# A change to a kernel

A Trainium2 kernel in Tile. Each change is traced through the code before it is run; then its result is given, and at the end why.

## The inputs

From the reference program:

~~~python
kernel_name = 'mk_cond_seq_d1_seqx_r2_a43de0'
~~~

The reference program's inputs, by name, type and shape:

~~~text
x: float32 [16, 512, 512]
cond_1024: float32 [16, 512]
mask_BxSxSx11_ik0: int32 [16, 512, 512, 11]
L0_cond_W_self: float32 [512, 1024]
L0_cond_b_self: float32 [512]
L0_cond_w_bias: float32 [11]
L0_cond_b_bias: float32 []
L0_cond_Wq: float32 [2, 512, 512]
L0_cond_bq: float32 [2, 512]
L0_cond_Wk: float32 [2, 512, 512]
L0_cond_bk: float32 [2, 512]
L0_cond_Wout: float32 [2, 16, 32, 512]
L0_cond_bout: float32 [2, 512]
~~~

## The kernel

This version passes the check below.

~~~python
from contextlib import ExitStack
import concourse.bass as bass
import concourse.tile as tile
from concourse import mybir
from concourse._compat import with_exitstack
F32 = mybir.dt.float32
I32 = mybir.dt.int32
AF = mybir.ActivationFunctionType
ALU = mybir.AluOpType
AX = mybir.AxisListType
P = 128
NEG = -9000000000000000.0
@with_exitstack
def gat_kernel(
    ctx: ExitStack,
    tc: tile.TileContext,
    xT,
    xn,
    xkvT,
    qT,
    adj,
    wsT,
    b_self,
    b_row,
    w_bias,
    b_bias,
    wq,
    bq,
    wkT,
    bk,
    woT,
    bout,
    out,
):
    nc = tc.nc
    B, F, N = xT.shape
    NG, L = adj.shape[3], adj.shape[4]
    H, DH = 16, 32
    C = F // P
    HL = P // DH
    NT = N // P
    BM = B * NG
    S = 2 * NG
    W = H * S
    R = P // 2
    SCALE = float(1.0 / DH**0.5)
    PSUM = bass.MemoryType.PSUM
    DRAM = bass.MemoryType.DRAM
    const = ctx.enter_context(tc.tile_pool(name="const", bufs=1))
    dram = ctx.enter_context(tc.tile_pool(name="dram", bufs=1, space=DRAM))
    load = ctx.enter_context(tc.tile_pool(name="load", bufs=2))
    sfp = ctx.enter_context(tc.tile_pool(name="sfp", bufs=3))
    msk = ctx.enter_context(tc.tile_pool(name="msk", bufs=2))
    ps_s = ctx.enter_context(tc.tile_pool(name="ps_s", bufs=2, space=PSUM))
    ps_acc = ctx.enter_context(tc.tile_pool(name="ps_acc", bufs=4, space=PSUM))
    ws_v = const.tile([P, C, F], F32, name="ws_v")
    qw = const.tile([P, C, B], F32, name="qw")
    bo = const.tile([P, C], F32, name="bo")
    wb_sb = const.tile([P, L], F32, name="wb_sb")
    bb_sb = const.tile([P, 1], F32, name="bb_sb")
    kvn = const.tile([P, C, BM], F32, name="kvn")
    g0 = const.tile([P, C, W], F32, name="g0")
    zero = const.tile([32, P], F32, name="zero")
    cq_d = dram.tile([B, H, 2, NG], F32, name="cq_d")
    vw_d = dram.tile([2, BM, F], F32, name="vw_d")
    bd_d = dram.tile([B, 32, HL, 2, C, DH], F32, name="bd_d")
    g_d = dram.tile([C * C, P, B - 2, W // C], F32, name="g_d")
    g1_d = dram.tile([C * C, P, W // C], F32, name="g1_d")
    nz_d = dram.tile([B, N], F32, name="nz_d")
    xs, xns, rss, adjs, nzs, sfs, cqs, gs, vds = {}, {}, {}, {}, {}, {}, {}, {}, {}
    adds, fulls, wts, outs, held, sf_ps, conds, prods = {}, {}, {}, [], [None], {}, {}, {}
    def load_x(b):
        xs[b] = load.tile([P, C, N], F32, tag="x", name=f"x{b}", bufs=4)
        nc.sync.dma_start(xs[b], xT[b].rearrange("(c p) n -> p c n", p=P))
    def load_xn(b, h):
        t = xns[b, h] = load.tile([P, 2, F], F32, tag="xn", name=f"xn{b}_{h}")
        nc.sync.dma_start(t, xn[b].rearrange("(p j) f -> p j f", j=4)[:, 2 * h : 2 * h + 2])
    def load_adj(b, h):
        t = adjs[b, h] = load.tile([P, 2, S * L], I32, tag="adj", name=f"adj{b}_{h}", bufs=3)
        nc.sync.dma_start(
            t, adj[b, h * 2 * P : (h + 1) * 2 * P].rearrange("(t p) d m l -> p t (d m l)", p=P)
        )
    def load_cq(b):
        cqs[b] = load.tile([P, H // 2, S], F32, tag="cq", name=f"cq{b}")
        for a in range(2):
            nc.sync.dma_start(
                cqs[b][bass.ts(a, R)].rearrange("p h m -> p (h m)"),
                cq_d[b : b + 1, bass.ts(a, H // 2)].rearrange("b h d m -> b (h d m)").partition_broadcast(R),
            )
    def load_keys(b):
        gs[b] = gp.tile([P, C, W], F32, tag="g", name=f"g{b}")
        src = g1_d if b == 1 else g_d[:, :, b - 2]
        nc.sync.dma_start(gs[b].rearrange("p c (a w) -> p (c a) w", a=C), src.rearrange("x p w -> p x w"))
    def load_values(b):
        vds[b] = gp.tile([P, HL, 2, C, DH], F32, tag="vd", name=f"vd{b}", bufs=1)
        for q in range(4):
            nc.sync.dma_start(vds[b][bass.ts(q, 32)], bd_d[b])
    bb = bd_d.rearrange("b r e i c g -> b r e i (c g)")
    def clear_blocks(zero):
        for e in range(HL):
            for i in range(2):
                j = (e * S) // 32 + i
                lo, hi = max(e * S, 32 * j) - 32 * j, min(e * S + S, 32 * j + 32) - 32 * j
                for a, z in ((0, lo), (hi, 32)):
                    if a < z:
                        nc.sync.dma_start(
                            bb[:, a:z, e, i].rearrange("b r w -> r b w"),
                            zero[: z - a].unsqueeze(1).to_broadcast([z - a, B, P]),
                        )
    def blocks():
        vv = vw_d.rearrange("d (b m) (e w) -> d b m e w", m=NG, e=HL)
        for e in range(HL):
            for i in range(2):
                j = (e * S) // 32 + i
                for d in range(2):
                    lo = max(e * S + d * NG, 32 * j)
                    hi = min(e * S + (d + 1) * NG, 32 * j + 32)
                    if lo < hi:
                        m, r = lo - e * S - d * NG, lo - 32 * j
                        nc.sync.dma_start(bb[:, r : r + hi - lo, e, i], vv[d, :, m : m + hi - lo, e])
    def row_sum(b, j):
        if j == 0:
            rss[b] = msk.tile([P, 4], F32, tag="rs", name=f"rs{b}")
        t = xns[b, j // 2]
        nc.scalar.activation(t[:, j % 2], t[:, j % 2], AF.Identity, accum_out=rss[b][:, j : j + 1])
    def row_mask(b, queue=nc.sync):
        t = msk.tile([P, 4], F32, tag="nz4", name=f"nz4_{b}")
        nc.vector.tensor_scalar(t, rss[b], 0.0, None, ALU.not_equal)
        queue.dma_start(nz_d[b].rearrange("(p j) -> p j", j=4), t)
    def load_nz(b, queue=nc.sync):
        nzs[b] = load.tile([P, N], F32, tag="nz", name=f"nz{b}")
        queue.dma_start(nzs[b], nz_d[b : b + 1].partition_broadcast(P))
    def row_sums(b):
        t = rss[b] = load.tile([P, 2, F], F32, tag="xn", name=f"rx{b}")[:, 0]
        nc.gpsimd.tensor_add(t, xs[b][:, 0], xs[b][:, 1])
        for k in range(2, C):
            nc.gpsimd.tensor_add(t, t, xs[b][:, k])
    def row_flags(b):
        ps = ps_acc.tile([P, 512], F32, tag="acc", name=f"ps_nz{b}")
        nc.tensor.matmul(ps[:, :N], ones, rss[b], start=True, stop=True)
        nzs[b] = load.tile([P, N], F32, tag="nz", name=f"nz{b}")
        nc.vector.tensor_scalar(nzs[b], ps[:, :N], 0.0, None, ALU.not_equal)
    def self_feat(b, f, h, parts=((0, range(C)), (1, range(C)))):
        lo, hi = max(NG, h * N // 2), (h + 1) * N // 2
        for i, ks in parts:
            if (i, ks[0]) == (0, 0):
                if (f, h) == (0, 0):
                    sfs[b] = sfp.tile([P, C, N], F32, tag="sf", name=f"sf{b}")
                    nc.scalar.copy(sfs[b][:, :, :NG], kvn[:, :, bass.ts(b, NG)])
                held[0] = ps_acc.tile([P, 512], F32, tag="acc", name=f"ps_sf{b}_{f}{h}")
            for k in ks:
                for a in range(2):
                    nc.tensor.matmul(
                        held[0][bass.ts(a, R), i * N // 2 : i * N // 2 + hi - lo],
                        ws_v[:, k, bass.ds((2 * f + i) * P + a * R, R)], xs[b][:, k, lo:hi],
                        start=(k == 0), stop=(k == C - 1),
                    )
            if (i, ks[-1]) == (1, C - 1):
                sf_ps[b, f, h] = held[0]
    def self_copy(b, f, h):
        lo, hi = max(NG, h * N // 2), (h + 1) * N // 2
        ps = sf_ps.pop((b, f, h))
        for i in range(2):
            nc.vector.scalar_tensor_tensor(
                sfs[b][:, 2 * f + i, lo:hi], nzs[b][:, lo:hi], qw[:, 2 * f + i, b : b + 1],
                ps[:, i * N // 2 : i * N // 2 + hi - lo], ALU.mult, ALU.add,
            )
    def mask_mul(b, h):
        a = adjs[b, h]
        p = prods[b, h] = msk.tile([P, 2 * S, L], F32, tag="prod", name=f"prod{b}_{h}", bufs=1)
        nc.scalar.copy(p.rearrange("p m l -> p (m l)"), a.rearrange("p t m -> p (t m)"))
        nc.gpsimd.tensor_mul(p, p, wb_sb.unsqueeze(1).to_broadcast([P, 2 * S, L]))
    def mask_count(b, h):
        a = adjs.pop((b, h))
        cond = conds[b, h] = msk.tile([P, 2 * S], F32, tag="cond", name=f"cond{b}_{h}")
        nc.vector.tensor_reduce(cond, a.rearrange("p t (m l) -> p (t m) l", l=L), AX.X, ALU.add)
        nc.vector.tensor_scalar(cond, cond, 0.0, NEG, ALU.is_le, ALU.mult)
    def mask_add(b, h):
        nm = 2 * S
        lb = msk.tile([P, nm], F32, tag="lb", name=f"lb{b}_{h}")
        nc.vector.tensor_reduce(lb, prods.pop((b, h)), AX.X, ALU.add)
        add = msk.tile([P, nm], F32, tag="add", name=f"add{b}_{h}")
        nc.vector.scalar_tensor_tensor(add, conds.pop((b, h)), bb_sb, lb, ALU.add, ALU.add)
        both = adds[b, h] = msk.tile([P, 2, 2, S], F32, tag="both", name=f"both{b}_{h}")
        for a in range(2):
            for g in range(2):
                nc.scalar.copy(
                    both[bass.ts(a, R), :, g], add[bass.ts(g, R)].rearrange("p (t m) -> p t m", t=2)
                )
    def full_add(b, nt):
        f = fulls[b, nt] = msk.tile([P, H * S], F32, tag="full", name=f"full{b}_{nt}").rearrange(
            "p (g h m) -> p g h m", g=2, m=S
        )
        shape = [P, 2, H // 2, S]
        nc.gpsimd.tensor_add(
            f, cqs[b].unsqueeze(1).to_broadcast(shape),
            adds[b, nt // 2][:, nt % 2].unsqueeze(2).to_broadcast(shape),
        )
    def scores(b, nt, g, ps):
        keys = gs[b].rearrange("p c (a w) -> p c a w", a=2)
        for k in range(C):
            for a in range(2):
                nc.tensor.matmul(
                    ps[bass.ts(a, R), g, : W // 2], sfs[b][:, k, bass.ds(nt * P + g * R, R)], keys[:, k, a],
                    start=(k == 0), stop=(k == C - 1),
                )
    full = [P, 2, H, NG]
    def weigh(b, nt, ps):
        pw = ps[:, :, : W // 2]
        p4 = pw.rearrange("p a (h m) -> p a h m", m=NG)
        nc.vector.tensor_add(pw, pw, fulls.pop((b, nt)).rearrange("p g h m -> p g (h m)"))
        mx = soft.tile([P, 2, H], F32, tag="mx", name=f"mx{b}_{nt}")
        nc.vector.tensor_reduce(mx, p4, AX.X, ALU.max)
        s = soft.tile(full, F32, tag="s", name=f"s{b}_{nt}", bufs=3)
        nc.vector.tensor_sub(s, p4, mx.unsqueeze(3).to_broadcast(full))
        return s
    def expo(s):
        sw = s.rearrange("p a h m -> p (a h m)")
        nc.scalar.activation(sw, sw, AF.Exp)
    def weigh_half(b, nt, ps, s, a):
        pw = ps[:, a, : W // 2]
        p3 = pw.rearrange("p (h m) -> p h m", m=NG)
        f = fulls[b, nt].rearrange("p g h m -> p g (h m)")[:, a]
        nc.vector.tensor_add(pw, pw, f)
        mx = soft.tile([P, H], F32, tag="mxh", name=f"mx{b}_{nt}{a}")
        nc.vector.tensor_reduce(mx, p3, AX.X, ALU.max)
        nc.vector.tensor_sub(s[:, a], p3, mx.unsqueeze(2).to_broadcast([P, H, NG]))
        nc.scalar.activation(s[:, a], s[:, a], AF.Exp)
    def turn_half(b, nt, s, a):
        sm = soft.tile([P, H], F32, tag="smh", name=f"sm{b}_{nt}{a}")
        nc.vector.tensor_reduce(sm, s[:, a], AX.X, ALU.add)
        nc.vector.reciprocal(sm, sm)
        nc.vector.tensor_mul(s[:, a], s[:, a], sm.unsqueeze(2).to_broadcast([P, H, NG]))
        nc.vector.transpose(
            wts[b][:, nt, bass.ts(a, W // 2)], s[:, a].rearrange("p h m -> p (h m)")
        )
    def normal(b, nt, s):
        sm = soft.tile([P, 2, H], F32, tag="sm", name=f"sm{b}_{nt}")
        nc.vector.tensor_reduce(sm, s, AX.X, ALU.add)
        nc.vector.reciprocal(sm, sm)
        nc.gpsimd.tensor_mul(s, s, sm.unsqueeze(3).to_broadcast(full))
    def turn(b, nt, s):
        if nt == 0:
            wts[b] = work.tile([P, NT, W], F32, tag="wt", name=f"wt{b}")
        nc.vector.transpose(wts[b][:, nt], s.rearrange("p a h m -> p (a h m)"))
    def attend(b, n, banks, tiles=slice(0, NT)):
        wt = wts[b][:, tiles].rearrange("p t (g w) -> p (t g) w", g=2)
        for i in range(2):
            for e in range(HL):
                j = n * HL * S // 32 + e * S // 32 + i
                for q in range(4):
                    r = bass.ts(q, 32)
                    nc.tensor.matmul(
                        banks[q][bass.ts(e, DH)].rearrange("p (t n) -> p t n", n=32),
                        vds[b][r, e, i, q // 2 * 2 + n], wt[r, :, bass.ts(j, 32)],
                        start=(i == 0), stop=(i == 1),
                    )
    def nodes(t, q):
        return t.rearrange("p c (t q n) -> p (c t) q n", q=2, n=32)[:, :, q]
    def finish(b, o, ns, banks):
        for q in range(4):
            c = bass.ds(q // 2 * 2 + ns[0], len(ns))
            nc.vector.tensor_add(
                nodes(o[:, c], q % 2), banks[q].rearrange("p (a n) -> p a n", n=32),
                nodes(sfs[b][:, c], q % 2),
            )
        for n in ns:
            for k in (n, n + 2):
                nc.scalar.activation(o[:, k], o[:, k], AF.Relu, bias=bo[:, k : k + 1])
    def residual(b, c, o):
        nc.gpsimd.tensor_add(o[:, c], o[:, c], xs[b][:, c])
        outs.append((b, c, o))
    def store():
        for b, c, o in outs:
            nc.sync.dma_start(out[b, bass.ts(c, P)], o[:, c])
        outs.clear()
    with tc.tile_pool(name="setup", bufs=1) as sp:
        wq_sb = sp.tile([P, 2, C, F], F32, name="wq_sb")
        wo_sb = sp.tile([P, 2, C, F], F32, name="wo_sb")
        khT = sp.tile([P, 2 * C, BM], F32, name="khT")
        kvT = sp.tile([P, C, BM], F32, name="kvT")
        q_sb = sp.tile([P, C, B], F32, name="q_sb")
        bs_sb = sp.tile([P, C], F32, name="bs_sb")
        bk_sb = sp.tile([P, 2, C], F32, name="bk_sb")
        bq_sb = sp.tile([P, 2, C], F32, name="bq_sb")
        bo_sb = sp.tile([P, 2, C], F32, name="bo_sb")
        bqw = sp.tile([P, 2, C], F32, name="bqw")
        bqbd = sp.tile([P, 2, C, DH], F32, name="bqbd")
        ones = sp.tile([P, P], F32, name="ones")
        br_sb = sp.tile([P, F], F32, name="br_sb")
        ws_q = load.tile([P, C, F], F32, tag="x", name="ws_q", bufs=4)
        wk_sb = [sfp.tile([P, C, F], F32, tag="sf", name=f"wk{d}") for d in range(2)]
        with tc.tile_pool(name="setup_k", bufs=1) as sk, tc.manual_schedule():
            xkv = sk.tile([P, C, BM], F32, name="xkv")
            nzk = sk.tile([P, BM], F32, name="nzk")
            rsk = sk.tile([P, BM], F32, name="rsk")
            nc.vector.memset(ones, 1.0)
            nc.vector.memset(bqbd, 0.0)
            nc.gpsimd.memset(zero, 0.0)
            warm = ps_acc.tile([P, 512], F32, tag="acc", name="ps_warm")
            for _ in range(8):
                nc.tensor.matmul(warm[:, :P], ones, ones, start=True, stop=True)
            def rows(sb, src):
                nc.sync.dma_start(sb, src.rearrange("(c p) f -> p c f", p=P))
            def kv_rows(k, n):
                rows(xkv[:, k : k + n], xkvT[k * P : (k + n) * P])
                rows(ws_v[:, k : k + n], wsT[k * P : (k + n) * P])
            kv_rows(0, 1)
            kv_rows(1, 1)
            kv_rows(2, 2)
            rows(q_sb, qT)
            rows(ws_q, wsT[F:])
            nc.sync.dma_start(bs_sb, b_self)
            for d in range(2):
                rows(wk_sb[d], wkT[d])
            nc.sync.dma_start(bk_sb, bk)
            for d in range(2):
                rows(wq_sb[:, d], wq[d])
            nc.sync.dma_start(br_sb, b_row.partition_broadcast(P))
            load_x(0)
            nc.sync.dma_start(wb_sb, w_bias.partition_broadcast(P))
            load_adj(0, 0)
            nc.sync.dma_start(bq_sb, bq)
            nc.sync.dma_start(bb_sb, b_bias.partition_broadcast(P))
            nc.sync.dma_start(bo_sb, bout)
            for d in range(2):
                rows(wo_sb[:, d], woT[d])
            load_x(1)
            load_adj(0, 1)
            nc.gpsimd.tensor_add(rsk, xkv[:, 0], xkv[:, 1])
            for k in range(2, C):
                nc.gpsimd.tensor_add(rsk, rsk, xkv[:, k])
            kv_ps = [ps_acc.tile([P, 512], F32, tag="acc", name=f"ps_kv{fc}") for fc in range(C)]
            def kv_terms(fc, k):
                nc.tensor.matmul(
                    kv_ps[fc][:, :BM], ws_v[:, k, bass.ts(fc, P)], xkv[:, k],
                    start=(k == 0), stop=(k == C - 1),
                )
            for k in range(2):
                for fc in range(C):
                    kv_terms(fc, k)
            for fc in range(2):
                for k in range(2, C):
                    kv_terms(fc, k)
            ps = ps_s.tile([P, 2, 512], F32, tag="s", name="ps_q")
            for fc in range(C):
                for i in range(C):
                    nc.tensor.matmul(
                        ps[:, fc % 2, fc // 2 * B : (fc // 2 + 1) * B],
                        ws_q[:, i, bass.ts(fc, P)], q_sb[:, i],
                        start=(i == 0), stop=(i == C - 1),
                    )
            nc.vector.tensor_copy(
                qw.rearrange("p (i a) b -> p a i b", a=2),
                ps[:, :, : 2 * B].rearrange("p a (i b) -> p a i b", b=B),
            )
            ps = ps_s.tile([P, 2, 512], F32, tag="s", name="ps_nzk")
            nc.tensor.matmul(ps[:, 0, :BM], ones, rsk, start=True, stop=True)
            nc.vector.tensor_scalar(nzk, ps[:, 0, :BM], 0.0, None, ALU.not_equal)
            for fc in range(2, C):
                for k in range(2, C):
                    kv_terms(fc, k)
            for fc in range(C):
                qp = sk.tile([P, B, NG], F32, tag="qp", name=f"qp{fc}", bufs=3)
                engine = nc.gpsimd if fc % 2 else nc.vector
                engine.tensor_mul(
                    qp, nzk.rearrange("p (b m) -> p b m", m=NG),
                    qw[:, fc].unsqueeze(2).to_broadcast([P, B, NG]),
                )
                nc.vector.tensor_add(
                    kvn[:, fc], kv_ps[fc][:, :BM], qp.rearrange("p b m -> p (b m)")
                )
                nc.scalar.activation(kvT[:, fc], kvn[:, fc], AF.Identity, bias=bs_sb[:, fc : fc + 1])
            row_sums(0)
            def key_rows(d, jc):
                ps = ps_acc.tile([P, 512], F32, tag="acc", name=f"ps_k{d}{jc}")
                for k in range(C):
                    nc.tensor.matmul(
                        ps[:, :BM], wk_sb[d][:, k, bass.ts(jc, P)], kvT[:, k],
                        start=(k == 0), stop=(k == C - 1),
                    )
                nc.scalar.activation(
                    khT[:, d * C + jc], ps[:, :BM], AF.Identity, bias=bk_sb[:, d, jc : jc + 1],
                )
            def bias_terms(d, c):
                t = msk.tile([P, H * S], F32, tag="full", name=f"bqt{d}{c}")[:, :F]
                nc.vector.scalar_tensor_tensor(
                    t, wq_sb[:, d, c], 1.0, br_sb, ALU.mult, ALU.mult, accum_out=bqw[:, d, c : c + 1],
                )
            def biases():
                nc.vector.tensor_add(bqw, bqw, bq_sb)
                for hl in range(HL):
                    nc.vector.tensor_scalar(
                        bqbd[bass.ts(hl, DH), :, :, hl], bqw[bass.ts(hl, DH)], SCALE, None, ALU.mult
                    )
                nc.vector.tensor_add(bo, bo_sb[:, 0], bo_sb[:, 1])
                nc.vector.tensor_add(bo, bo, bs_sb)
        with tc.tile_pool(name="setup_g", bufs=4) as sg, tc.manual_schedule():
            def bias_scores(d):
                ps = ps_acc.tile([P, 512], F32, tag="acc", name=f"ps_c{d}")
                for c in range(C):
                    nc.tensor.matmul(
                        ps[bass.ts(c, DH), :BM], bqbd[:, d, c], khT[:, d * C + c],
                        start=True, stop=True,
                    )
                t = msk.tile([P, H * S], F32, tag="full", name=f"c{d}")[:, :BM]
                nc.scalar.copy(t, ps[:, :BM])
                for c in range(C):
                    nc.gpsimd.dma_start(
                        cq_d[:, bass.ts(c, HL), d].rearrange("b h m -> h b m"),
                        t[c * DH : c * DH + HL].rearrange("p (b m) -> p b m", m=NG),
                    )
            def values(t, ds, k):
                rows = min(P, BM - t * P)
                if k == 0:
                    held[0] = ps_acc.tile([P, 512], F32, tag="acc", name=f"ps_v{t}{ds[0]}")
                ps = held[0]
                for i, d in enumerate(ds):
                    nc.tensor.matmul(
                        ps[bass.ds(i * rows, rows)], kvT[:, k, bass.ds(t * P, rows)], wo_sb[:, d, k],
                        start=(k == 0), stop=(k == C - 1),
                    )
                if k == C - 1:
                    v = msk.tile([P, H * S], F32, tag="full", name=f"v{t}{ds[0]}")[:, :F].rearrange(
                        "p (e c g) -> p e c g", c=C, g=DH
                    )
                    nc.vector.tensor_copy(v, ps.rearrange("p (c e g) -> p e c g", c=C, g=DH))
                    for i, d in enumerate(ds):
                        nc.gpsimd.dma_start(
                            vw_d[d, bass.ds(t * P, rows)],
                            v[bass.ds(i * rows, rows)].rearrange("p e c g -> p (e c g)"),
                        )
            stages = {}
            HB = B // 2
            def keys(runs):
                pairs = [ps_s.tile([P, 2, 512], F32, tag="s", name=f"ps_g{runs[0]}{i}") for i in range(2)]
                at = 0
                for fc, hg, d, lo, hi in runs:
                    n = (hi - lo) * HB * NG
                    for hl in range(HL):
                        r = bass.ts(hl, DH)
                        nc.tensor.matmul(
                            pairs[hl // 2][:, hl % 2, at : at + n], wq_sb[r, d, hg, bass.ts(fc, P)],
                            khT[r, d * C + hg, lo * HB * NG : hi * HB * NG], start=True, stop=True,
                        )
                    at += n
                at = 0
                for fc, hg, d, lo, hi in runs:
                    n = (hi - lo) * HB * NG
                    if (fc, hg) not in stages:
                        stages[fc, hg] = sg.tile([P, B, HL, 2, NG], F32, tag="st", name=f"st{fc}{hg}")
                    st = stages[fc, hg]
                    for half in range(2):
                        to = st[:, lo * HB : hi * HB, bass.ts(half, 2), d].rearrange("p b h m -> p h b m")
                        of = pairs[half][:, :, at : at + n].rearrange("p h (b m) -> p h b m", m=NG)
                        if half == 0:
                            nc.scalar.activation(to, of, AF.Copy, scale=SCALE)
                        else:
                            nc.vector.tensor_scalar(to, of, SCALE, None, ALU.mult)
                    at += n
                    if d == 1 and hi == 2:
                        nc.sync.dma_start(
                            g0[:, fc, bass.ts(hg, W // C)], st[:, 0].rearrange("p h d m -> p (h d m)")
                        )
                        nc.sync.dma_start(g1_d[C * fc + hg], st[:, 1].rearrange("p h d m -> p (h d m)"))
                        nc.sync.dma_start(g_d[C * fc + hg], st[:, 2:])
            def self_step(b, f, h, i, k):
                self_feat(b, f, h, ((i, (k, k + 1)),))
                if (i, k) == (1, C - 2):
                    self_copy(b, f, h)
            other = [(biases, ()), (row_flags, (0,)), (bias_scores, (0,)), (bias_scores, (1,))]
            other += [(self_step, (0, 0, 0, i, k)) for i in range(2) for k in (0, 2)]
            other += [(values, (t, (d,), k)) for t in range(2) for d in range(2) for k in range(C)]
            other += [(values, (2, (0, 1), k)) for k in range(C)] + [(row_flags, (1,))]
            other += [(self_step, (0, 1, 0, i, k)) for i in range(2) for k in (0, 2)]
            halves = [(fc, hg, d, i) for fc in range(C) for hg in range(C) for d in range(2) for i in range(2)]
            bursts = []
            for n in range(0, len(halves), 3):
                runs = []
                for fc, hg, d, i in halves[n : n + 3]:
                    if runs and runs[-1][:3] == (fc, hg, d):
                        runs[-1] = (fc, hg, d, runs[-1][3], i + 1)
                    else:
                        runs.append((fc, hg, d, i, i + 1))
                bursts.append(runs)
            rest = [(d, hg) for hg in range(C) for d in range(2)]
            first = None
            done = 0
            for n, runs in enumerate(bursts):
                while rest and any(fc == 0 and (d, hg) == rest[0] for fc, hg, d, _, _ in runs):
                    key_rows(*rest.pop(0))
                    if n == 0:
                        key_rows(*rest.pop(0))
                keys(runs)
                if rest:
                    for d in range(2):
                        bias_terms(d, n)
                    continue
                first = n if first is None else first
                while done * (len(bursts) - first) < (n + 1 - first) * len(other):
                    f, args = other[done]
                    f(*args)
                    done += 1
                if n == 6:
                    mask_mul(0, 0)
                    mask_count(0, 0)
                if n == 8:
                    mask_add(0, 0)
                    load_cq(0)
                    row_sums(1)
                if n == 18:
                    full_add(0, 0)
    soft = ctx.enter_context(tc.tile_pool(name="soft", bufs=2))
    gp = ctx.enter_context(tc.tile_pool(name="gp", bufs=2))
    work = ctx.enter_context(tc.tile_pool(name="work", bufs=2))
    gs[0] = g0
    with tc.manual_schedule():
        load_keys(1)
        prev = None
        o = None
        banks = None
        for b in range(B):
            def ahead(nt):
                if nt < 2:
                    return ((b, nt, 1),)
                return ((b + 1, 0, 0), (b + 1, 1, 0)) if nt == 3 and b + 1 < B else ()
            for nt in range(NT):
                store()
                if nt == 0 and b + 2 < B:
                    load_xn(b + 2, 0)
                    load_xn(b + 2, 1)
                if nt == 1:
                    if b + 1 < B:
                        load_adj(b + 1, 0)
                        load_cq(b + 1)
                    if b == 0:
                        clear_blocks(zero)
                        blocks()
                if nt == 2:
                    load_values(b)
                    if 0 < b < B - 1:
                        load_keys(b + 1)
                    if b + 2 < B:
                        load_x(b + 2)
                    if b + 1 < B:
                        load_adj(b + 1, 1)
                if prev is not None:
                    normal(*prev)
                ps = ps_s.tile([P, 2, 512], F32, tag="s", name=f"ps_s{b}_{nt}")
                for part in ahead(nt):
                    self_feat(*part)
                if nt == 2 and b > 0:
                    banks = [ps_acc.tile([P, 512], F32, tag="acc", name=f"ps_o{b - 1}_{q}") for q in range(4)]
                    for n in range(2):
                        attend(b - 1, n, [t[:, bass.ts(n, N // 2)] for t in banks])
                    o = work.tile([P, C, N], F32, tag="o", name=f"o{b - 1}")
                    finish(b - 1, o, (0, 1), banks)
                for g in range(2):
                    scores(b, nt, g, ps)
                if nt == 0:
                    mask_mul(b, 1)
                    mask_count(b, 1)
                if nt == 1:
                    mask_add(b, 1)
                if nt == 2 and b + 1 < B:
                    mask_mul(b + 1, 0)
                    mask_count(b + 1, 0)
                if nt == 3 and b + 1 < B:
                    mask_add(b + 1, 0)
                last = b == B - 1
                for part in ahead(nt):
                    self_copy(*part)
                if nt == 3 and b + 2 < B:
                    row_mask(b + 2)
                if last and nt == NT - 1:
                    s = soft.tile(full, F32, tag="s", name=f"s{b}_{nt}", bufs=3)
                    weigh_half(b, nt, ps, s, 0)
                    turn(*prev)
                    weigh_half(b, nt, ps, s, 1)
                else:
                    s = weigh(b, nt, ps)
                    expo(s)
                    if prev is not None:
                        turn(*prev)
                if nt < NT - 1:
                    full_add(b, nt + 1)
                elif b + 1 < B:
                    full_add(b + 1, 0)
                if nt >= 2 and b > 0:
                    residual(b - 1, 2 * nt - 4, o)
                    residual(b - 1, 2 * nt - 3, o)
                if b + 2 < B:
                    if 0 < nt < 3:
                        row_sum(b + 2, 2 * nt - 2)
                        row_sum(b + 2, 2 * nt - 1)
                    if nt == 3:
                        load_nz(b + 2)
                prev = (b, nt, s)
        store()
        b = B - 1
        turn_half(*prev, 0)
        turn_half(*prev, 1)
        o = work.tile([P, C, N], F32, tag="o", name=f"o{b}")
        out_b = out[b].rearrange("(c p) n -> p c n", p=P)
        most = [ps_acc.tile([P, 512], F32, tag="acc", name=f"ps_o{b}_{q}") for q in range(4)]
        pairs = [ps_s.tile([P, 2, 512], F32, tag="s", name=f"ps_o{b}_{q}_2") for q in range(2)]
        rest = [pairs[q // 2][:, q % 2] for q in range(4)]
        parts = []
        for lo, hi, banks in ((0, NT - 1, most), (NT - 1, NT, rest)):
            width = (hi - lo) * R
            parts.append((slice(2 * lo, 2 * hi), slice(lo * P, hi * P), width, banks))
            for n in range(2):
                attend(b, n, [t[:, bass.ts(n, width)] for t in banks], slice(lo, hi))
        for ts, ns, width, banks in parts:
            for q in range(4):
                c = bass.ds(q // 2 * 2, 2)
                def of(t):
                    return t[:, c].rearrange("p c (t q n) -> p c t q n", q=2, n=32)[:, :, ts, q % 2]
                nc.vector.tensor_add(
                    of(o), banks[q][:, : 2 * width].rearrange("p (c t n) -> p c t n", c=2, n=32), of(sfs[b])
                )
            for c in range(C):
                nc.scalar.activation(o[:, c, ns], o[:, c, ns], AF.Relu, bias=bo[:, c : c + 1])
        ns = parts[0][1]
        for c in range(3):
            nc.gpsimd.tensor_add(o[:, c, ns], o[:, c, ns], xs[b][:, c, ns])
            nc.sync.dma_start(out_b[:, c, ns], o[:, c, ns])
        ns = parts[1][1]
        nc.vector.tensor_add(o[:, :, ns], o[:, :, ns], xs[b][:, :, ns])
        nc.sync.dma_start(out_b[:, :, ns], o[:, :, ns])
        ns = parts[0][1]
        nc.vector.tensor_add(o[:, 3, ns], o[:, 3, ns], xs[b][:, 3, ns])
        nc.sync.dma_start(out_b[:, 3, ns], o[:, 3, ns])
def kernel(**inputs):
    import numpy as np
    import concourse.bacc as bacc
    from concourse.bass_utils import run_bass_kernel_spmd
    given = {k: np.asarray(v) for k, v in inputs.items()}
    x = given["x"]
    mask = given["mask_BxSxSx11_ik0"]
    w = {k[len("L0_cond_"):]: v for k, v in given.items() if k.startswith("L0_cond_")}
    B, N, F = x.shape
    NG = 20
    def chunked(a):
        return np.moveaxis(a.reshape(*a.shape[:-1], F // P, P), -1, 0)
    host = {
        "xT": x.transpose(0, 2, 1),
        "xn": x,
        "xkvT": x[:, :NG].reshape(B * NG, F).T,
        "qT": given["cond_1024"].T,
        "adj": np.stack([mask[:, :, :NG], mask[:, :NG].transpose(0, 2, 1, 3)], axis=2),
        "wsT": w["W_self"].T,
        "b_self": chunked(w["b_self"]),
        "b_row": w["b_self"].reshape(1, -1),
        "w_bias": w["w_bias"].reshape(1, -1),
        "b_bias": w["b_bias"].reshape(1, 1),
        "wq": w["Wq"],
        "bq": chunked(w["bq"]),
        "wkT": w["Wk"].transpose(0, 2, 1),
        "bk": chunked(w["bk"]),
        "woT": w["Wout"].reshape(2, F, F).transpose(0, 2, 1),
        "bout": chunked(w["bout"]),
    }
    nc = bacc.Bacc("TRN2", target_bir_lowering=False, num_devices=1)
    arrays, args = {}, []
    for name, a in host.items():
        a = np.ascontiguousarray(a)
        arrays[f"in_{name}"] = a
        args.append(nc.dram_tensor(f"in_{name}", a.shape, mybir.dt.from_np(a.dtype), kind="ExternalInput").ap())
    args.append(nc.dram_tensor("out_T", (B, F, N), F32, kind="ExternalOutput").ap())
    with tile.TileContext(nc) as tc:
        gat_kernel(tc, *args)
    r = run_bass_kernel_spmd(nc, [arrays], core_ids=[0])
    return np.ascontiguousarray(np.asarray(r.results[0]["out_T"]).transpose(0, 2, 1))
~~~

## The check

Each version is built for the chip and then run in the instruction-level simulator with its race detector on. The run must end, and the outputs must be finite and agree with the reference within bounds. A version can fail by a data race, a semaphore race, a deadlock, NaN or inf, wrong values, a read of memory that it has not written, or a refusal by the build. The simulator fills memory that was never written with NaN and refuses most reads of bytes that still belong to an earlier tile. Tile gives a tile its slot at its first write; tiles of one tag take their slots in the order in which the code first writes them, while other ready work may be reordered; a deadlock over slots is found when the kernel is built. The race detector takes semaphore waits and drains, with what follows from them, as order. Queue order serves between TensorE's matmuls and transposes, except in the row-tile case below; on another engine it does not order a compute instruction's write after an earlier compute instruction's read, whatever the distance. It also counts as data races, when nothing orders them, two engines on one PSUM bank and 32-partition quadrant, reads included; two matmuls from different row tiles of one tiling mode into one bank and quadrant; and two Pool instructions in which different Q7 cores both read or both write the same 16 partitions, the cores being counted from each operand's start partition. A wait on an engine's compute instruction covers its earlier compute instructions. Most reads of SBUF or PSUM bytes last written under another tensor's name are refused, padding included.

## Change 1, to the kernel above

~~~diff
--- before.py
+++ after.py
@@ -61,6 +61,7 @@
     kvn = const.tile([P, C, BM], F32, name="kvn")
     g0 = const.tile([P, C, W], F32, name="g0")
     zero = const.tile([32, P], F32, name="zero")
+    ident = const.tile([P, P], F32, name="ident")
     cq_d = dram.tile([B, H, 2, NG], F32, name="cq_d")
     vw_d = dram.tile([2, BM, F], F32, name="vw_d")
     bd_d = dram.tile([B, 32, HL, 2, C, DH], F32, name="bd_d")
@@ -196,13 +197,16 @@
             f, cqs[b].unsqueeze(1).to_broadcast(shape),
             adds[b, nt // 2][:, nt % 2].unsqueeze(2).to_broadcast(shape),
         )
-    def scores(b, nt, g, ps):
+    def put_masks(b, nt, g, ps):
+        f = fulls[b, nt].rearrange("p g h m -> p g (h m)")
+        nc.tensor.matmul(ps[:, g, : W // 2], ident, f[:, g], start=True, stop=False)
+    def scores(b, nt, g, ps, start=True):
         keys = gs[b].rearrange("p c (a w) -> p c a w", a=2)
         for k in range(C):
             for a in range(2):
                 nc.tensor.matmul(
                     ps[bass.ts(a, R), g, : W // 2], sfs[b][:, k, bass.ds(nt * P + g * R, R)], keys[:, k, a],
-                    start=(k == 0), stop=(k == C - 1),
+                    start=start and k == 0, stop=(k == C - 1),
                 )
     full = [P, 2, H, NG]
     def weigh(b, nt, ps):
@@ -220,8 +224,6 @@
     def weigh_half(b, nt, ps, s, a):
         pw = ps[:, a, : W // 2]
         p3 = pw.rearrange("p (h m) -> p h m", m=NG)
-        f = fulls[b, nt].rearrange("p g h m -> p g (h m)")[:, a]
-        nc.vector.tensor_add(pw, pw, f)
         mx = soft.tile([P, H], F32, tag="mxh", name=f"mx{b}_{nt}{a}")
         nc.vector.tensor_reduce(mx, p3, AX.X, ALU.max)
         nc.vector.tensor_sub(s[:, a], p3, mx.unsqueeze(2).to_broadcast([P, H, NG]))
@@ -243,7 +245,7 @@
         if nt == 0:
             wts[b] = work.tile([P, NT, W], F32, tag="wt", name=f"wt{b}")
         nc.vector.transpose(wts[b][:, nt], s.rearrange("p a h m -> p (a h m)"))
-    def attend(b, n, banks, tiles=slice(0, NT)):
+    def attend(b, n, banks, tiles=slice(0, NT), start=True):
         wt = wts[b][:, tiles].rearrange("p t (g w) -> p (t g) w", g=2)
         for i in range(2):
             for e in range(HL):
@@ -253,7 +255,7 @@
                     nc.tensor.matmul(
                         banks[q][bass.ts(e, DH)].rearrange("p (t n) -> p t n", n=32),
                         vds[b][r, e, i, q // 2 * 2 + n], wt[r, :, bass.ts(j, 32)],
-                        start=(i == 0), stop=(i == 1),
+                        start=start and i == 0, stop=(i == 1),
                     )
     def nodes(t, q):
         return t.rearrange("p c (t q n) -> p (c t) q n", q=2, n=32)[:, :, q]
@@ -297,6 +299,11 @@
             nc.vector.memset(ones, 1.0)
             nc.vector.memset(bqbd, 0.0)
             nc.gpsimd.memset(zero, 0.0)
+            nc.gpsimd.memset(ident, 0.0)
+            nc.gpsimd.affine_select(
+                out=ident, in_=ident, pattern=[[-1, P]], compare_op=ALU.not_equal, fill=1.0,
+                base=0, channel_multiplier=1,
+            )
             warm = ps_acc.tile([P, 512], F32, tag="acc", name="ps_warm")
             for _ in range(8):
                 nc.tensor.matmul(warm[:, :P], ones, ones, start=True, stop=True)
@@ -555,8 +562,11 @@
                         attend(b - 1, n, [t[:, bass.ts(n, N // 2)] for t in banks])
                     o = work.tile([P, C, N], F32, tag="o", name=f"o{b - 1}")
                     finish(b - 1, o, (0, 1), banks)
+                final = b == B - 1 and nt == NT - 1
                 for g in range(2):
-                    scores(b, nt, g, ps)
+                    if final:
+                        put_masks(b, nt, g, ps)
+                    scores(b, nt, g, ps, not final)
                 if nt == 0:
                     mask_mul(b, 1)
                     mask_count(b, 1)
@@ -567,12 +577,16 @@
                     mask_count(b + 1, 0)
                 if nt == 3 and b + 1 < B:
                     mask_add(b + 1, 0)
-                last = b == B - 1
+                if b == B - 1 and nt < 2:
+                    if nt == 0:
+                        biased = work.tile([P, C, N], F32, tag="o", name="biased")
+                    for c in (2 * nt, 2 * nt + 1):
+                        nc.scalar.activation(biased[:, c], sfs[b][:, c], AF.Identity, bias=bo[:, c : c + 1])
                 for part in ahead(nt):
                     self_copy(*part)
                 if nt == 3 and b + 2 < B:
                     row_mask(b + 2)
-                if last and nt == NT - 1:
+                if final:
                     s = soft.tile(full, F32, tag="s", name=f"s{b}_{nt}", bufs=3)
                     weigh_half(b, nt, ps, s, 0)
                     turn(*prev)
@@ -584,6 +598,10 @@
                         turn(*prev)
                 if nt < NT - 1:
                     full_add(b, nt + 1)
+                    if b == B - 1 and nt < 2:
+                        ns = slice(nt * (N - P), N)
+                        for c in (2 * nt, 2 * nt + 1):
+                            nc.gpsimd.tensor_add(biased[:, c, ns], biased[:, c, ns], xs[b][:, c, ns])
                 elif b + 1 < B:
                     full_add(b + 1, 0)
                 if nt >= 2 and b > 0:
@@ -600,7 +618,7 @@
         b = B - 1
         turn_half(*prev, 0)
         turn_half(*prev, 1)
-        o = work.tile([P, C, N], F32, tag="o", name=f"o{b}")
+        o = gp.tile([P, C, W], F32, tag="g", name=f"o{b}")[:, :, :N]
         out_b = out[b].rearrange("(c p) n -> p c n", p=P)
         most = [ps_acc.tile([P, 512], F32, tag="acc", name=f"ps_o{b}_{q}") for q in range(4)]
         pairs = [ps_s.tile([P, 2, 512], F32, tag="s", name=f"ps_o{b}_{q}_2") for q in range(2)]
@@ -608,29 +626,40 @@
         parts = []
         for lo, hi, banks in ((0, NT - 1, most), (NT - 1, NT, rest)):
             width = (hi - lo) * R
-            parts.append((slice(2 * lo, 2 * hi), slice(lo * P, hi * P), width, banks))
+            ts = slice(2 * lo, 2 * hi)
+            def of(t, q):
+                c = bass.ds(q // 2 * 2, 2)
+                return t[:, c].rearrange("p c (t q n) -> p c t q n", q=2, n=32)[:, :, ts, q % 2]
+            for q in range(4):
+                for n in range(2):
+                    nc.tensor.matmul(
+                        banks[q][:, bass.ts(n, width)].rearrange("p (t n) -> p t n", n=32), ident,
+                        of(biased, q)[:, n], start=True, stop=False,
+                    )
             for n in range(2):
-                attend(b, n, [t[:, bass.ts(n, width)] for t in banks], slice(lo, hi))
-        for ts, ns, width, banks in parts:
-            for q in range(4):
-                c = bass.ds(q // 2 * 2, 2)
-                def of(t):
-                    return t[:, c].rearrange("p c (t q n) -> p c t q n", q=2, n=32)[:, :, ts, q % 2]
-                nc.vector.tensor_add(
-                    of(o), banks[q][:, : 2 * width].rearrange("p (c t n) -> p c t n", c=2, n=32), of(sfs[b])
-                )
-            for c in range(C):
-                nc.scalar.activation(o[:, c, ns], o[:, c, ns], AF.Relu, bias=bo[:, c : c + 1])
-        ns = parts[0][1]
-        for c in range(3):
-            nc.gpsimd.tensor_add(o[:, c, ns], o[:, c, ns], xs[b][:, c, ns])
-            nc.sync.dma_start(out_b[:, c, ns], o[:, c, ns])
-        ns = parts[1][1]
-        nc.vector.tensor_add(o[:, :, ns], o[:, :, ns], xs[b][:, :, ns])
-        nc.sync.dma_start(out_b[:, :, ns], o[:, :, ns])
-        ns = parts[0][1]
-        nc.vector.tensor_add(o[:, 3, ns], o[:, 3, ns], xs[b][:, 3, ns])
-        nc.sync.dma_start(out_b[:, 3, ns], o[:, 3, ns])
+                attend(b, n, [t[:, bass.ts(n, width)] for t in banks], slice(lo, hi), False)
+            parts.append([
+                (of(o, q), banks[q][:, : 2 * width].rearrange("p (c t n) -> p c t n", c=2, n=32), of(xs[b], q))
+                for q in range(4)
+            ])
+        def end(to, ps, x):
+            nc.vector.tensor_max(to, ps, x)
+        def send(c, lo, hi, queue):
+            queue.dma_start(out_b[:, c : c + 2, lo * P : hi * P], o[:, c : c + 2, lo * P : hi * P])
+        end(*parts[0][0])
+        end(*parts[0][1])
+        send(0, 0, NT - 1, nc.sync)
+        for to, ps, x in parts[0][2:]:
+            for n in range(2):
+                nc.scalar.activation(to[:, n], ps[:, n], AF.Relu)
+        for n in (2, 3):
+            ns = slice(0, (NT - 1) * P)
+            nc.gpsimd.tensor_add(o[:, n, ns], o[:, n, ns], xs[b][:, n, ns])
+        send(2, 0, NT - 1, nc.sync)
+        for q in range(4):
+            end(*parts[1][q])
+            if q % 2:
+                send(q - 1, NT - 1, NT, nc.scalar)
 def kernel(**inputs):
     import numpy as np
     import concourse.bacc as bacc
~~~

### Trace

1. The diff, hunk by hunk.
 - `ident`: new const tile [128,128] F32, 512 B per partition, filled on Pool by `memset` and `affine_select`.
 - `put_masks`: new matmul of `ident` with `fulls[b, nt]` into `ps[:, g, :W//2]`. `scores` gains `start`.
 - `weigh_half`: loses the VectorE add of the mask.
 - `attend`: gains `start`.
 - Main loop: `final` replaces `last`. At b == B-1, nt < 2, a new tile `biased` (pool `work`, tag "o") is filled by ScalarE from `sfs[b]` and `bo`.
 - After `full_add`: Pool adds `xs[b]` to parts of `biased`.
 - Tail: `o` moves to `gp`, tag "g". Banks are seeded with `ident` × `biased`, `attend` accumulates, then `tensor_max` or Relu plus add, then stores on the sync and scalar queues.

2. Sizes. `nz_d` is viewed as `(p j)` with j=4, so N=512, NT=4. F=512 gives C=4 (from the 512-wide bank uses). `values(2, (0, 1), k)` fills 128 partitions with two blocks of `rows`, so rows=64, BM=256+64=320 and B=16. W=16·40=640. The mask name gives L=11.

3. Does `ident` still fit during setup? Bytes per partition, small tiles rounded to 32.
 - const: 8192+256+32+64+32+5120+10240+512+512 = 24960.
 - load: 32768+8192+10560+2560+4096 = 58176.
 - sfp: 24576.
 - msk: 64+64+3520+640+640+640+1280+5120 = 11968.
 - setup: 32768+10240+5120+256+32+128+1024+512+2048 = 52128.
 - setup_g: 4·10240 = 40960.
 The total is 212768. The Trainium skill's SBUF page gives about 208 KiB usable, 212992 B. By this sum it fits. The margin is thin, and the "about" leaves a small risk of refusal.

4. Filling `ident`. The `memset` writes 0; `affine_select` keeps the input where p − col is not 0 and fills 1.0 elsewhere, which is an identity. Both are Pool writes of SBUF over the same 128 partitions, so each core touches its own 16. The first reader is the final tile's matmul, ordered by Tile on the tile's accesses. This closes.

5. Mask seeding at b=15, nt=3. `fulls[15, 3]` is written by `full_add(b, nt + 1)` at nt=2 and never popped on this path. `put_masks` writes [128, 320] fp32 in bank g with start, which clears and sets the bits of all four quadrants. `scores(..., not final)` then passes start=False, so all eight matmuls accumulate. The 64-column halves use the full 128 rows, so no row tile differs. The mask is added exactly once, since the add in `weigh_half` is gone. This closes.

6. Slots for `biased`. Tag "o" has 2 bufs; first writes run o12, o13, biased (b=15, nt=0), o14 (b=15, nt=2). `biased` takes o12's slot, whose last store was issued early in b=14. o14 takes o13's slot, whose last stores are issued by `store()` at the start of b=15, nt=0. No cycle appears. For tag "g", o15 takes g14's slot, done by b=14's last scores. [128,4,640] sliced to 512 columns is within bounds.

7. Who writes what `biased` reads? The new line is `nc.scalar.activation(biased[:, c], sfs[b][:, c], AF.Identity, bias=bo[:, c : c + 1])`, over all 512 columns of chunks c = 2·nt and 2·nt+1. The writers of `sfs[15]` are:
 - `nc.scalar.copy(sfs[b][:, :, :NG], kvn...)` in `self_feat` at (f,h)=(0,0): columns 0..19;
 - `self_copy(b, f, h)`: chunks 2f and 2f+1, columns 20..255 for h=0 and 256..511 for h=1.

8. When do these run? `ahead(3)` at b=14 returns (15,0,0) and (15,1,0), so columns 0..255 of all four chunks exist before b=15. `ahead(0)` at b=15 returns (15,0,1), and `ahead(1)` returns (15,1,1). The second halves are therefore written only inside b=15, at nt=0 for chunks 0,1 and at nt=1 for chunks 2,3.

9. Order inside b=15, nt=0. `self_feat(15, 0, 1)` runs first but only fills the PSUM bank `held[0]`. Then come scores, `mask_mul` and `mask_count`, then the new block with the two activations on `sfs[15][:, 0]` and `sfs[15][:, 1]`. Only after it comes `for part in ahead(nt): self_copy(*part)`. So the activation is issued before the write of columns 256..511 of chunks 0 and 1.

10. Could another line have written those columns, or could Tile move the read behind the write? No other line writes `sfs`. Tile records accesses in the order of the code: the read comes first, so the later `self_copy` becomes a write after a read and waits for the activation. Besides, the region is under `tc.manual_schedule()`. Nothing puts the write first.

11. What lies in those bytes? Tag "sf" has 3 slots: wk0, wk1, sf0, sf1, sf2, and so on. sf15 takes the slot of sf12, whose columns 256..511 were written under that name. The bytes are thus not NaN; they carry sf12's values. The check refuses most reads of bytes last written under another tensor's name. The same happens at nt=1 with chunks 2 and 3, since `self_copy(15, 1, 1)` also follows its activation.

12. Remaining places. The algebra is sound: for chunks 0,1 and the last tile, biased holds sf+bo+x and max(ps, x) equals relu(·)+x; for chunks 2,3 on tiles 0..2 it holds sf+bo, then Relu, then the Pool add. Tail seeding writes whole banks: `start=True` for n=1 clears n=0's bits, yet its data were written by n=0.

13. That last clearing needs a follow-up. `first_mm` clears the bits of the whole 2 KiB bank, by the Trainium skill's PSUM page. The seeds run n=0 then n=1 in the same bank, both with start. After n=1 the bits of n=0's columns are clear, so `attend(b, 0, ..., start=False)` overwrites at i=0 and loses that seed. On a chip this would give wrong values in chunks 0 and 2, but it comes after step 9's read. Step 12's reassurance on seeding is withdrawn.

14. Weighing. The read of sf15's unwritten half at b=15, nt=0 is certain on every schedule and precedes the tail's lost seed. The SBUF margin could only bring an earlier refusal. The forecast is a failure by a read of another tile's data.

Verdict before the run: it reads memory that it has not written, or goes out of bounds (chance of passing: 2 in 100).

### Result

The version read memory that it had not written, or went out of bounds.

~~~text
RuntimeError: Attempt to read data for sbuf tensor sf15_5817 (id: 670) accessed memory that's potentially conflicting with
  - sf12_4796 (line 149, id: 554)
~~~

## Trying a fix

Steps 9 to 11 found it: the `biased` activation reads `sf15_5817` (id 670) before `self_copy`, over bytes still owned by `sf12_4796` (line 149, id 554). The read must follow `self_copy`, both times. Step 13's lost seed also needs `start` only at n=0.

~~~diff
--- before.py
+++ after.py
@@ -578,4 +578,6 @@
                 if nt == 3 and b + 1 < B:
                     mask_add(b + 1, 0)
+                for part in ahead(nt):
+                    self_copy(*part)
                 if b == B - 1 and nt < 2:
                     if nt == 0:
@@ -583,6 +585,4 @@
                     for c in (2 * nt, 2 * nt + 1):
                         nc.scalar.activation(biased[:, c], sfs[b][:, c], AF.Identity, bias=bo[:, c : c + 1])
-                for part in ahead(nt):
-                    self_copy(*part)
                 if nt == 3 and b + 2 < B:
                     row_mask(b + 2)
@@ -635,5 +635,5 @@
                     nc.tensor.matmul(
                         banks[q][:, bass.ts(n, width)].rearrange("p (t n) -> p t n", n=32), ident,
-                        of(biased, q)[:, n], start=True, stop=False,
+                        of(biased, q)[:, n], start=(n == 0), stop=False,
                     )
             for n in range(2):
~~~

Each activation now follows the copy that completes its two chunks, and `biased` is still first written before `o14`. The n=0 seed clears its bank; the n=1 seed overwrites clear columns and sets their bits, so `attend` adds to both. No space is added. The remaining risk is the untested tail, chiefly full-row seeds followed by 32-row matmuls in one bank; queue order should serve there. Chance of passing: 88 in 100.

The patched version stopped with an error in the simulator.

~~~text
RuntimeError: I-6228: start=False matmul into ps_o15_0_6182 outside an open accumulation group in that PSUM bank (none started, already stopped, or the data belongs to another group): missing start=True?
~~~

### A second try, on top of the first

The sf15 read is gone, and the tail runs now; the patch fell short on `stop`. Count from `ps_o15_0_6182`, likely one number per tile and matmul: six tiles take 6182 to 6187, eight seeds 6188 to 6195, the 32 matmuls of `attend` n=0 6196 to 6227. I-6228 is then n=1's first matmul, e=0, q=0. The n=1 seed without `start` was accepted. But n=0 ends with `stop=(i == 1)`, which closes the group in every quadrant of the bank, and n=1 goes on with `start=False`, which the change introduced. Both halves form one seeded group, so a seeded call may stop only at n=1, i=1. A new `start` would lose the seed. `attend` is the one place for both tail parts; unseeded calls keep their flags. `scores` stops once per quadrant.

~~~diff
--- before.py
+++ after.py
@@ -256,5 +256,5 @@
                         banks[q][bass.ts(e, DH)].rearrange("p (t n) -> p t n", n=32),
                         vds[b][r, e, i, q // 2 * 2 + n], wt[r, :, bass.ts(j, 32)],
-                        start=start and i == 0, stop=(i == 1),
+                        start=start and i == 0, stop=(i == 1 and (start or n == 1)),
                     )
     def nodes(t, q):
~~~

In each seeded bank one group now runs from the n=0 seed through 16 `attend` matmuls, and each quadrant stops once, in n=1 at i=1. The second tail part uses the same calls on its own four banks, so it closes too. Nothing moves and no space is added. What remains untested is the rest of the tail: values from the seeds, `tensor_max` and the stores, all of which recount correctly. Chance of passing: 88 in 100.

The patched version passed the check.

The run confirms the patched version as a whole; it was not run on a chip. It cures the read of `sf15` by order and keeps both seedings. No run kept `start=True` on both seeds with the rest mended, so the loss of n=0's seed is argued from the flags, not shown by a run. The new `stop` only satisfies the simulator's group rule: by the Trainium skill's PSUM page that flag changes nothing on hardware, so the second try quiets the check and leaves a chip's results as they were. What a chip would meet is mended by the first try. Given up: the `biased` activations may no longer run before `self_copy`.

## Why change 1 failed

Most reads of bytes last written under another tensor's name are refused; the rule comes from the stated check. Before the change, the first read of those halves in the code was in `scores` at nt=2 (columns 256 to 383) and nt=3 (columns 384 to 511), after the `self_copy` calls that wrote them. A chip would be harmed too (not run): the code itself makes `biased` hold batch 12's features for half the nodes, giving wrong output.

The runs showed a second fault, by the simulator's rule, in the accumulation groups of the tail. The message's rule is that a matmul with `start=False` must fall inside an open group of its PSUM bank; a matmul with `stop=True` closes the group on the quadrants it writes. Before the change each call of `attend` opened its own groups with `start=(i == 0)`, so its stop at i=1 harmed nothing. With both seeds issued ahead of both calls and neither call starting a group, the first call's stop came too early.

A further slip, which no run reached unpatched, is the second seed's `start=True`: by the Trainium skill's PSUM page it clears the written-bits of the whole bank in those quadrants.

The trace in hindsight. The forecast was right. Steps 8 to 11 decided it: the halves written by `ahead`, the read placed before `self_copy`, and the slot of `sf12`. Step 12's algebra holds for the intended values, but two of its other claims were false. "Tail seeding writes whole banks" is wrong, since the two seeds together write 384 of a bank's 512 columns in `most` and 128 in `rest`. Treating n=0's seed as safe was wrong too, as step 13 found; the patched version gives `start` to the n=0 seed alone. The trace checked `start` in the tail but not `stop`, which the first try's run then reported. The total in step 3, 212768 B against about 208 KiB, recounts correctly, and the build reached the simulation, so its doubt about space is settled.

To carry over. When a new whole-tile read is added beside a tile filled in halves over several loop trips, list which trip writes each column range and check that the last such write precedes the read in the code. When a seed joins several matmul calls into one accumulation group, follow both flags through the bank: one start at the first matmul, and, for the simulator's group rule, in each quadrant one stop at the last.
